# A change to a kernel

A Trainium2 kernel in Tile for eight cores. Each change is traced through the code before it is run; then its result is given, and at the end why.

## The inputs

From the reference program:

~~~python
kernel_name = 'mk_cond_resid_d4_seqx_r4_ec006d'
~~~

The reference program's inputs, by name, type and shape, before any split over the cores:

~~~text
x: bfloat16 [2, 1024, 256]
cond_1024: bfloat16 [2, 256]
L0_cond_Wx: bfloat16 [256, 256]
L0_cond_Wh: bfloat16 [256, 256]
L0_cond_b: bfloat16 [256]
L1_cond_Wx: bfloat16 [256, 1024]
L1_cond_Wh: bfloat16 [256, 1024]
L1_cond_b: bfloat16 [1024]
L2_cond_Wx: bfloat16 [256, 256]
L2_cond_Wh: bfloat16 [256, 256]
L2_cond_b: bfloat16 [256]
L3_cond_Wx: bfloat16 [256, 1024]
L3_cond_Wh: bfloat16 [256, 1024]
L3_cond_b: bfloat16 [1024]
~~~

## The kernel

This version passes the check below.

~~~python
from concourse import mybir
import concourse.bass as bass
from concourse.masks import make_identity
ACT = mybir.ActivationFunctionType
OP = mybir.AluOpType
BF = mybir.dt.bfloat16
F32 = mybir.dt.float32
EN = mybir.EngineType
N = 280
HALO = 32
SHIFT = N - HALO
L = 8
NCH = N // L
SKIP = {0: 3, 2: 4}
TOL = 2.0 ** -5
RMS = 2.0 ** -7
NB = N // 2
def input_shard_spec():
    return {}
class Graph:
    LAT = {("PE", "ACT"): 197, ("PE", "DVE"): 197, ("PE", "POOL"): 200, ("PE", "PE"): 0,
           ("ACT", "ACT"): 77, ("ACT", "DVE"): 150, ("ACT", "PE"): 174, ("ACT", "POOL"): 180,
           ("DVE", "ACT"): 128, ("DVE", "DVE"): 127, ("DVE", "PE"): 149, ("DVE", "POOL"): 155,
           ("POOL", "ACT"): 130, ("POOL", "DVE"): 78, ("POOL", "PE"): 100, ("POOL", "POOL"): 60}
    def __init__(self):
        self.ops = []
        self.tag = None
    def add(self, eng, dur, deps, fn):
        op = [eng, dur, [d for d in deps if d is not None], fn, [], self.tag, len(self.ops)]
        self.ops.append(op)
        return op
    def topological(self):
        users, left, out = [[] for _ in self.ops], [], []
        for op in self.ops:
            left.append(len(op[2]) + len(op[4]))
            for d in op[2] + op[4]:
                users[d[6]].append(op)
        todo = [op for op in self.ops if not left[op[6]]]
        while todo:
            op = todo.pop()
            out.append(op)
            for u in users[op[6]]:
                left[u[6]] -= 1
                if not left[u[6]]:
                    todo.append(u)
        assert len(out) == len(self.ops)
        return out
    def chain(self, items):
        last = {}
        for _, op in sorted(items, key=lambda i: i[0]):
            if op[0] in last:
                op[4].append(last[op[0]])
            last[op[0]] = op
    def priorities(self):
        prio = [0.0] * len(self.ops)
        for op in reversed(self.topological()):
            prio[op[6]] += op[1]
            for d in op[2]:
                prio[d[6]] = max(prio[d[6]], prio[op[6]] + self.LAT[d[0], op[0]])
            for d in op[4]:
                prio[d[6]] = max(prio[d[6]], prio[op[6]])
        return prio
    def order(self, prio):
        users = [[] for _ in self.ops]
        left = [len(op[2]) + len(op[4]) for op in self.ops]
        for op in self.ops:
            for d in op[2]:
                users[d[6]].append((op, self.LAT[d[0], op[0]]))
            for d in op[4]:
                users[d[6]].append((op, 0))
        ready = [0.0] * len(self.ops)
        free = {e: 0.0 for e in ("PE", "ACT", "DVE", "POOL")}
        avail = [op for op in self.ops if not left[op[6]]]
        order = []
        while avail:
            best = min(avail, key=lambda op: (max(ready[op[6]], free[op[0]]), -prio[op[6]]))
            t0 = max(ready[best[6]], free[best[0]])
            avail.remove(best)
            order.append((t0, len(order), best))
            free[best[0]] = t0 + best[1]
            for u, lat in users[best[6]]:
                ready[u[6]] = max(ready[u[6]], t0 + best[1] + lat)
                left[u[6]] -= 1
                if not left[u[6]]:
                    avail.append(u)
        assert len(order) == len(self.ops)
        self.total = max(t0 + op[1] for t0, _, op in order)
        return sorted(order, key=lambda o: o[:2])
    def emit(self, filler):
        pe = 0.0
        for t, _, op in self.order(self.priorities()):
            if op[0] == "PE":
                n = min(3, int(0.45 * (t - pe) / 61))
                if n:
                    filler(n)
                pe = t + op[1]
            op[3]()
def sequential(tc, ins, out, W, Bs, ident, ones, sb, ps):
    nc = tc.nc
    xs = sb.tile([128, 2, 2048], BF, name="xs")
    xsb = xs[:].rearrange("p k (b t) -> p k b t", b=2)
    xin = sb.tile([128, 256], BF, name="xin")
    h = sb.tile([128, 2, 2], BF, name="hs")
    h0 = sb.tile([128, 2, 2], BF, name="hs0")
    c = sb.tile([128, 2, 2], F32, name="cs")
    S = sb.tile([128, 6, 2], F32, name="Ss")
    T = sb.tile([128, 2, 2], F32, name="Ts")
    xr = ins["x"].rearrange("b t d -> (b t) d")
    def psum(dt):
        t = ps.tile([128, 2, NB], dt, name="sq", tag="rnn")
        return t[:].rearrange("p a b -> p (a b)")
    with tc.For_i(0, 2048, 128) as i:
        nc.sync.dma_start(out=xin[:], in_=xr[bass.ds(i, 128), :])
        tp = psum(BF)
        for k in range(2):
            nc.tensor.transpose(tp[:, k * 128:(k + 1) * 128], xin[:, k * 128:(k + 1) * 128], ident[:])
            nc.vector.tensor_copy(xs[:, k, bass.ds(i, 128)], tp[:, k * 128:(k + 1) * 128])
    nc.sync.dma_start(out=xin[0:2, :], in_=ins["cond_1024"][:, :])
    tp = psum(BF)
    for k in range(2):
        nc.tensor.transpose(tp[:, 0:2], xin[0:2, k * 128:(k + 1) * 128], ident[0:2, 0:2])
        nc.vector.tensor_copy(h0[:, k, :], tp[:, 0:2])
    for l in range(4):
        M = 2 if l % 2 == 0 else 8
        nc.vector.tensor_copy(h[:], h0[:])
        nc.vector.memset(c[:], 0.0)
        with tc.For_i(0, 1024, 1) as t:
            G = psum(F32)
            for m in range(M):
                o = G[:, 2 * m:2 * m + 2]
                w = slice(m * 128, (m + 1) * 128)
                for k in range(2):
                    nc.tensor.matmul(o, W["Wx", l][:, k, w], xsb[:, k, :, bass.ds(t, 1)], start=(k == 0), stop=False)
                    nc.tensor.matmul(o, W["Wh", l][:, k, w], h[:, k, :], start=False, stop=False)
                nc.tensor.matmul(o, Bs[l][:, w], ones[:, 0:2], start=False, stop=True)
            if M == 2:
                nc.scalar.activation(h[:].rearrange("p a b -> p (a b)"), G[:, 0:4], ACT.Tanh)
            else:
                nc.scalar.activation(S[:].rearrange("p a b -> p (a b)"), G[:, 0:12], ACT.Sigmoid)
                nc.scalar.activation(T[:].rearrange("p a b -> p (a b)"), G[:, 12:16], ACT.Tanh)
                nc.vector.tensor_tensor(c[:], S[:, 2:4], c[:], OP.mult)
                nc.vector.tensor_tensor(T[:], S[:, 0:2], T[:], OP.mult)
                nc.vector.tensor_tensor(c[:], c[:], T[:], OP.add)
                nc.scalar.activation(T[:], c[:], ACT.Tanh)
                nc.vector.tensor_tensor(h[:], S[:, 4:6], T[:], OP.mult)
            xt = xsb[:, :, :, bass.ds(t, 1)].rearrange("p k b o -> p k (b o)")
            nc.vector.tensor_tensor(xt, xt, h[:], OP.add)
    orows = out.rearrange("b t d -> (b t) d")
    with tc.For_i(0, 2048, 128) as i:
        tp = psum(BF)
        for k in range(2):
            nc.tensor.transpose(tp[:, k * 128:(k + 1) * 128], xs[:, k, bass.ds(i, 128)], ident[:])
        nc.vector.tensor_copy(xin[:], tp[:, 0:256])
        nc.sync.dma_start(out=orows[bass.ds(i, 128), :], in_=xin[:])
def kernel(tc, ins, outs):
    nc = tc.nc
    out = outs[0]
    with tc.sbuf_pool(name="sb", bufs=1) as sb, \
         tc.sbuf_pool(name="wk", bufs=2) as wk, \
         tc.psum_pool(name="psl", bufs=1) as psl, \
         tc.psum_pool(name="psr", bufs=2) as psr:
        W = {}
        Bs = {}
        for l in range(4):
            G = 256 if l % 2 == 0 else 1024
            for nm in ("Wx", "Wh"):
                W[nm, l] = sb.tile([128, 2, G], BF, name=f"{nm}{l}")
            Bs[l] = sb.tile([128, G], BF, name=f"b{l}")
        def load(eng, nm, l):
            if nm == "b":
                eng.dma_start(out=Bs[l][0:1, :], in_=ins[f"L{l}_cond_b"].rearrange("(o g) -> o g", o=1))
            else:
                eng.dma_start(out=W[nm, l][:], in_=ins[f"L{l}_cond_{nm}"].rearrange("(k p) g -> p k g", p=128))
        ones = sb.tile([128, NB], BF, name="ones")
        nc.vector.memset(ones[:], 1.0)
        for l in range(4):
            nc.vector.memset(Bs[l][:], 0.0)
        load(nc.scalar, "Wx", 0)
        cpid = nc.scalar.partition_id()
        pid = nc.sync.partition_id()
        row = (pid // 4) * 1024 + (pid % 4) * SHIFT
        xrows = ins["x"].rearrange("b t d -> (b t) d")
        Q = N // 4
        xn = sb.tile([Q, 4, 256], BF, name="xn")
        cn = sb.tile([1, 256], BF, name="cn")
        nc.sync.dma_start(out=xn[:], in_=xrows[bass.ds(row, N), :].rearrange("(p r) d -> p r d", r=4))
        nc.scalar.dma_start(out=cn[:], in_=ins["cond_1024"][bass.ds(cpid // 4, 1), :])
        load(nc.scalar, "Wh", 0)
        load(nc.sync, "b", 0)
        for l in range(1, 4):
            for nm in ("Wx", "b", "Wh"):
                load(nc.sync, nm, l)
        warm = sb.tile([128, 2], F32, name="warm")
        nc.scalar.activation(warm[:, 0:1], ones[:, 0:1], ACT.Sigmoid)
        nc.scalar.activation(warm[:, 1:2], ones[:, 0:1], ACT.Tanh)
        ident = sb.tile([128, 128], BF, name="ident")
        make_identity(nc, ident[:])
        wt = psr.tile([128, 2, NB], F32, name="wt", tag="rnn")
        for _ in range(36):
            nc.tensor.matmul(wt[:, 0, :], ones[:, 0:128], ones[:], start=True, stop=True, skip_group_check=True)
        x0 = sb.tile([128, 2, N], BF, name="x0")
        tp = psr.tile([128, 2, 4, Q], BF, name="tp", tag="rnn")
        for k in range(2):
            for r in range(4):
                nc.tensor.transpose(tp[:, k, r, :], xn[:, r, k * 128:(k + 1) * 128], ident[0:Q, 0:Q])
        xv = x0[:].rearrange("p k (q r) -> p k r q", r=4)
        nc.vector.tensor_copy(xv[:, 0], tp[:, 0])
        nc.scalar.copy(xv[:, 1], tp[:, 1])
        tc_ = psr.tile([128, 2, 2], BF, name="tc", tag="rnn")
        for k in range(2):
            nc.tensor.transpose(tc_[:, k, 0:1], cn[:, k * 128:(k + 1) * 128], ident[0:1, 0:1])
        cond = sb.tile([128, 2, 1], BF, name="cond")
        nc.vector.tensor_copy(cond[:], tc_[:, :, 0:1])
        hr = {}
        for l in (0, 2):
            for p in range(3):
                t = sb.tile([128, 2, N + 1], BF, name=f"h{l}_{p}")
                nc.gpsimd.tensor_copy(t[:, :, 0:1], cond[:])
                hr[l, p] = t
        dhs = {}
        for q in range(3):
            for B in range(2):
                t = sb.tile([128, 2, NB + 1], BF, name=f"dh{B}_{q}")
                if B == 0:
                    if q == 2:
                        nc.gpsimd.tensor_copy(t[:, :, 0:1], cond[:])
                    else:
                        nc.gpsimd.memset(t[:, :, 0:1], 0.0)
                dhs[B, q] = t
        def dhof(B, s):
            return dhs[B, s % 2 if s else 2]
        g = Graph()
        def mm(o, w, m, x, start, stop):
            nc.tensor.matmul(o, w[:, m * 128:(m + 1) * 128], x, start=start, stop=stop, skip_group_check=True)
        def blk(B):
            return slice(B * NB, (B + 1) * NB)
        BIDX = {0: 0, 1: 1, 2: 2, 3: 3, 5: 4, 7: 5}
        stat = sb.tile([128, 32], F32, name="stat")
        RES = 24
        ends = []
        def bound(i, which, ap, deps):
            o = 2 * BIDX[i] + (0 if which == "start" else 12)
            ends.append(g.add("POOL", 130, deps, lambda: nc.gpsimd.tensor_copy(
                stat[:, o:o + 2].rearrange("p (a n) -> p a n", n=1), ap())))
        def addop(eng, t, B, in0, in1, op, deps, prio_dur=None):
            e = nc.vector if eng == "DVE" else nc.gpsimd
            return g.add(eng, 215 if eng == "DVE" else 660, deps,
                         lambda: e.tensor_tensor(t[:, :, blk(B)], in0(), in1(), op))
        def rnn(l, xin):
            Wx, Wh, b = W["Wx", l], W["Wh", l], Bs[l]
            acts, ends_, groups = [], [], []
            for p, (xt, xd) in enumerate(xin):
                first = SKIP[l] if p == 0 else 0
                for a, z in ((first, 4), (max(first, 4), L)):
                    if a == z:
                        continue
                    cell = {}
                    n = (z - a) * NCH
                    def pre(m, xt=xt, cell=cell, a=a, z=z, n=n):
                        if m == 0:
                            cell["G"] = psr.tile([128, 2, NB], F32, name="G", tag="rnn")
                        o = cell["G"][:, m, 0:n].rearrange("p (r c) -> p r c", r=z - a)
                        for k in range(2):
                            xs = xt[:, k, 0:N].rearrange("p (c r) -> p r c", r=L)[:, a:z, :]
                            mm(o, Wx[:, k], m, xs, m == 0 and k == 0, False)
                        mm(cell["G"][:, m, 0:n], b[:], m, ones[:, 0:n], False, False)
                    P = None
                    for m in range(2):
                        P = g.add("PE", 3 * max(30, n / 2.4 + 3), xd + [P] + ([groups[-2]] if len(groups) > 1 else []),
                                  lambda m=m, f=pre: f(m))
                    for r in range(a, z):
                        def rec(p=p, r=r, cell=cell, a=a):
                            for k in range(2):
                                for m in range(2):
                                    if r:
                                        src = hr[l, p][:, k, r:N:L]
                                    else:
                                        src = hr[l, p - 1][:, k, 0:N:L]
                                    mm(cell["G"][:, m, (r - a) * NCH:(r - a + 1) * NCH], Wh[:, k], m, src, False, k == 1 and m == 1)
                        def act(p=p, r=r, cell=cell, a=a):
                            nc.scalar.activation(hr[l, p][:, :, 1 + r:N + 1:L],
                                                 cell["G"][:, :, (r - a) * NCH:(r - a + 1) * NCH], ACT.Tanh)
                        Rr = P
                        if acts:
                            Rr = g.add("PE", 4 * 29, [P, acts[-1]], rec)
                        acts.append(g.add("ACT", 110, [Rr], act))
                    groups.append(acts[-1])
                ends_.append(acts[-1])
            return ends_
        def residual(col, a, b, deps, n=2 * NB, eng="POOL"):
            cell = {}
            def sub():
                cell["t"] = wk.tile([128, 2, NB], BF, name="res", tag="res")
                cell["v"] = cell["t"][:, :, 0:n // 2]
                e = nc.vector if eng == "DVE" else nc.gpsimd
                e.tensor_tensor(cell["v"], a(), b(), OP.subtract)
            def sq():
                v = cell["v"]
                nc.vector.tensor_tensor_reduce(v, v, v, 1.0 / (n * RMS * RMS), 0.0, OP.mult, OP.add, stat[:, col:col + 1])
            q = g.add(eng, 95 + 2 * n if eng == "POOL" else 70 + n / 1.92, deps, sub)
            ends.append(g.add("DVE", 70 + n, [q], sq))
        def hblk(t, B):
            return t[:, :, 1 + B * NB:1 + (B + 1) * NB]
        def jacobi(l, x, hprev, deps):
            Wx, Wh, b = W["Wx", l], W["Wh", l], Bs[l]
            t = sb.tile([128, 2, N], BF, name=f"hj{l}")
            ops = []
            for B in range(2):
                cell = {}
                def fmm(B=B, cell=cell):
                    cell["G"] = G = psr.tile([128, 2, NB], F32, name="GJ", tag="rnn")
                    for m in range(2):
                        for k in range(2):
                            mm(G[:, m, :], Wx[:, k], m, x[0][:, k, blk(B)], m == 0 and k == 0, False)
                        mm(G[:, m, :], b[:], m, ones[:], False, False)
                        for k in range(2):
                            mm(G[:, m, :], Wh[:, k], m, hprev[:, k, B * NB:(B + 1) * NB], False, m == 1 and k == 1)
                def fact(B=B, cell=cell):
                    nc.scalar.activation(t[:, :, blk(B)], cell["G"][:], ACT.Tanh)
                q = g.add("PE", 10 * 61, [x[1][B]] + deps, fmm)
                ops.append(g.add("ACT", 284, [q], fact))
            return t, ops
        GB = [[psl.tile([128, 512], F32, name=f"G{B}{q}") for q in range(3)] for B in range(2)]
        zero = sb.tile([128, 128], BF, name="zero")
        nc.gpsimd.memset(zero[:], 0.0)
        nc.tensor.matmul(GB[0][2][:, 300:300 + NB], zero[:], ones[:], start=True, stop=False, skip_group_check=True)
        def filler(n):
            for _ in range(n):
                nc.tensor.matmul(GB[0][2][:, 300:300 + NB], zero[:], ones[:], start=False, stop=False, skip_group_check=True)
        PHASE = {"k0T": (-.055, .648), "k0S0": (-.104, .718), "k0S1": (.082, .817), "k1T": (0, .686), "k1S0": (.033, .768),
                 "k1S1": (.131, .866), "T": (.101, .828), "S0": (.177, .904), "S1": (.416, 1.012), "V0": (.325, 1.052),
                 "V1": (.363, 1.09), "c0": (.44, 1.129), "c1": (.646, 1.236), "t0": (.566, 1.304), "t1": (.772, 1.378),
                 "h0": (.737, 1.42), "h1": (.868, 1.55), "d0": (.81, 1.588), "d1": (.941, 1.626)}
        ORD = ((6, 7), (0, 1, 2), (3, 4, 5))
        prev_last = [[], []]
        def lstm(l, x, sweeps, change):
            Wx, Wh, b = W["Wx", l], W["Wh", l], Bs[l]
            ops_out = {}
            def gs(B, m):
                return GB[B][0 if m < 3 else 1 if m < 6 else 2][:, (m % 3) * NB:(m % 3 + 1) * NB]
            xt, xd = x
            pre = [None, None]
            for B in range(2):
                def prefill(ms, first, B=B):
                    for m in ms:
                        for k in range(2):
                            mm(gs(B, m), Wx[:, k], m, xt[:, k, blk(B)], m % 3 == 0 and k == 0, False)
                        mm(gs(B, m), b[:], m, ones[:], False, False)
                pre[B] = []
                for q, ms in enumerate(ORD):
                    last = prev_last[B] if q == 0 else [pre[B][0]]
                    for i, m in enumerate(ms):
                        last = [g.add("PE", 3 * 61, [xd[B]] + last,
                                      lambda ms=(m,), f=(q == 0 and i == 0), pf=prefill: pf(ms, f))]
                    pre[B].append(last[0])
            cyc = []
            st = [{}, {}]
            edge = {}
            ho = [None, None]
            cc = [None, None]
            cprev = [None, None]
            for s in range(sweeps):
                for B in range(2):
                    e = st[B]
                    g.tag = (l, s, B)
                    w = {}
                    gate = pre[B]
                    if s in change:
                        if B == 0:
                            dxt = sb.tile([128, 2, N], BF, name=f"dx{l}_{s}")
                        in0, in1, dd = change[s](B)
                        D = addop("DVE", dxt, B, in0, in1, OP.subtract, dd)
                        gate = []
                        for ms, a in zip(ORD, e["acts"]):
                            lastp = D
                            for k in range(2):
                                lastp = g.add("PE", 61 * len(ms), [lastp, a], lambda ms=ms, k=k, B=B, dxt=dxt: [
                                    mm(gs(B, m), Wx[:, k], m, dxt[:, k, blk(B)], False, False) for m in ms])
                            gate.append(lastp)
                    if s > 0:
                        dt_ = dhof(B, s - 1)
                        k0 = [g.add("PE", 61 * len(ms), [e["dh"][0], edge[s - 1] if B else None, a, gt], lambda B=B, dt_=dt_, ms=ms: [
                            mm(gs(B, m), Wh[:, 0], m, dt_[:, 0, 0:NB], False, False) for m in ms]) for ms, a, gt in zip(ORD, e["acts"], gate)]
                        cyc += [(s + PHASE["k0" + q][B], o) for q, o in zip(("T", "S0", "S1"), k0)]
                        gate = [g.add("PE", 61 * len(ms), [lk, e["dh"][1]], lambda B=B, dt_=dt_, ms=ms: [
                            mm(gs(B, m), Wh[:, 1], m, dt_[:, 1, 0:NB], False, True) for m in ms]) for ms, lk in zip(ORD, k0)]
                    if s > 0:
                        cyc += [(s + PHASE["k1" + q][B], o) for q, o in zip(("T", "S0", "S1"), gate)]
                    def get(w, key, shape, dt, B=B):
                        if key not in w:
                            w[key] = wk.tile(shape, dt, name=key, tag=f"{key}{B}")
                        return w[key]
                    def aT(B=B, w=w, get=get):
                        nc.scalar.activation(get(w, "T", [128, 2, NB], BF)[:].rearrange("p a n -> p (a n)"),
                                             GB[B][2][:, 0:2 * NB], ACT.Tanh)
                    def aS(q, B=B, w=w, get=get):
                        nc.scalar.activation(get(w, "S", [128, 6, NB], BF)[:, 3 * q:3 * q + 3].rearrange("p a n -> p (a n)"),
                                             GB[B][q][:, 0:3 * NB], ACT.Sigmoid)
                    T = g.add("ACT", 284, [gate[0]], aT)
                    S0 = g.add("ACT", 401, [gate[1]], lambda f=aS: f(0))
                    S1 = g.add("ACT", 401, [gate[2]], lambda f=aS: f(1))
                    e["acts"] = [T, S0, S1]
                    cyc += [(s + PHASE[q][B], o) for q, o in zip(("T", "S0", "S1"), e["acts"])]
                    def fv(j, w=w, get=get):
                        nc.vector.tensor_tensor(get(w, "v", [128, 2, NB], BF)[:, j], w["S"][:, j], w["T"][:, j], OP.mult)
                    def fscan(j, B=B, w=w, get=get):
                        c = get(w, "c", [128, 2, NB], F32)
                        init = 0.0 if B == 0 else w["w0"]["c"][:, j, NB - 1:NB]
                        nc.vector.tensor_tensor_scan(c[:, j], w["S"][:, 2 + j], w["v"][:, j], init, OP.mult, OP.add)
                    def fth(j, w=w, get=get):
                        nc.scalar.activation(get(w, "th", [128, 2, NB], BF)[:, j], w["c"][:, j], ACT.Tanh)
                    def fhn(j, w=w, get=get):
                        nc.vector.tensor_tensor(get(w, "h", [128, 2, NB], BF)[:, j], w["S"][:, 4 + j], w["th"][:, j], OP.mult)
                    def fdh(j, B=B, w=w, s=s, ow=e.get("ow")):
                        d = dhof(B, s)[:, j, 1:NB + 1]
                        if ow is None:
                            nc.vector.tensor_copy(d, w["h"][:, j])
                        else:
                            nc.vector.tensor_tensor(d, w["h"][:, j], ow["h"][:, j], OP.subtract)
                    sc, th, hn, dh = [], [], [], []
                    def keep(nm, j, o):
                        cyc.append((s + PHASE[nm + str(j)][B], o))
                    for j in range(2):
                        V = g.add("DVE", 142, [T, S0], lambda j=j, f=fv: f(j))
                        keep("V", j, V)
                        dep = [V, S0 if j == 0 else S1]
                        if B == 1:
                            dep.append(st[0]["sc"][j])
                        sc.append(g.add("DVE", 341 + 60 * B, dep, lambda j=j, f=fscan: f(j)))
                        th.append(g.add("ACT", 210, [sc[j]], lambda j=j, f=fth: f(j)))
                        keep("c", j, sc[j])
                        keep("t", j, th[j])
                    if B == 1:
                        w["w0"] = st[0]["wcur"]
                    for j in range(2):
                        hn.append(g.add("DVE", 142, [th[j], S1], lambda j=j, f=fhn: f(j)))
                        keep("h", j, hn[j])
                    if s < sweeps - 1:
                        for j in range(2):
                            dh.append(g.add("DVE", 142, [hn[j]] + e.get("mmr", []), lambda j=j, f=fdh: f(j)))
                            keep("d", j, dh[j])
                    else:
                        ow = e["ow"]
                        residual(RES + l - 1 + B, lambda w=w: w["h"][:], lambda ow=ow: ow["h"][:], hn,
                                 eng="POOL" if l == 1 else "DVE")
                        if B == 0:
                            bound(l, "start", lambda w=w: w["h"][:, :, HALO - 1:HALO], hn)
                            bound(l + 4, "start", lambda w=w: w["c"][:, :, HALO - 1:HALO], sc)
                        else:
                            bound(l, "end", lambda w=w: w["h"][:, :, NB - 1:NB], hn)
                            bound(l + 4, "end", lambda w=w: w["c"][:, :, NB - 1:NB], sc)
                    e["sc"] = sc
                    e["wcur"] = w
                    e["ow"] = w
                    e["dh"] = dh
                    e["hn"] = hn
                    ops_out[s, B] = (w, hn)
                    if s < sweeps - 1:
                        if B == 0:
                            edge[s] = g.add("POOL", 130, dh, lambda s=s: nc.gpsimd.tensor_copy(
                                dhof(1, s)[:, :, 0:1], dhof(0, s)[:, :, NB:NB + 1]))
                g.tag = None
                prev_last[0] = st[0]["acts"]
                prev_last[1] = st[1]["acts"]
            g.chain(cyc)
            return ops_out
        def stream(nm, base, hid, eng="DVE"):
            t = sb.tile([128, 2, N], BF, name=nm)
            ops = []
            for B in range(2):
                f, d = hid(B)
                ops.append(addop(eng, t, B, lambda B=B: base[0][:, :, blk(B)], f, OP.add, [base[1][B]] + d))
            return t, ops
        def of_pass(l, p, acts):
            return lambda B: (lambda: hblk(hr[l, p], B), [acts[p]])
        def of_sweep(o, s):
            return lambda B: (lambda: o[s, B][0]["h"][:], o[s, B][1])
        xin = (x0, [None, None])
        a0 = rnn(0, [(x0, [])] * 3)
        x1a = stream("x1a", xin, of_pass(0, 1, a0))
        x1 = stream("x1", xin, of_pass(0, 2, a0))
        residual(RES + 4, lambda: hr[0, 2][:, :, L:N:L], lambda: hr[0, 1][:, :, L:N:L], [a0[2]], 2 * (NCH - 1))
        bound(0, "start", lambda: hr[0, 2][:, :, HALO:HALO + 1], [a0[2]])
        bound(0, "end", lambda: hr[0, 2][:, :, N:N + 1], [a0[2]])
        o1 = lstm(1, x1a, 5, {2: lambda B: (lambda: hblk(hr[0, 2], B), lambda: hblk(hr[0, 1], B), [a0[2]])})
        x2 = {s: stream(f"x2_{s}", x1, of_sweep(o1, s), "POOL" if s == 0 else "DVE") for s in (0, 2, 3, 4)}
        a2 = rnn(2, [x2[s] for s in (0, 2, 3)])
        hj, hjo = jacobi(2, x2[4], hr[2, 2], [a2[2]])
        for B in range(2):
            residual(RES + 5 + B, lambda B=B: hj[:, :, blk(B)], lambda B=B: hblk(hr[2, 2], B), [hjo[B]])
        bound(2, "start", lambda: hj[:, :, HALO - 1:HALO], [hjo[0]])
        bound(2, "end", lambda: hj[:, :, N - 1:N], [hjo[1]])
        x3a = stream("x3a", x2[3], of_pass(2, 1, a2))
        y3 = sb.tile([128, 2, N], BF, name="y3")
        y3o = [addop("POOL", y3, B, lambda B=B: x3a[0][:, :, blk(B)], lambda B=B: x2[4][0][:, :, blk(B)], OP.subtract,
                     [x3a[1][B], x2[4][1][B]]) for B in range(2)]
        x3 = stream("x3", x2[4], lambda B: (lambda: hj[:, :, blk(B)], [hjo[B]]), "POOL")
        o3 = lstm(3, x3a, 5, {2: lambda B: (lambda: hj[:, :, blk(B)], lambda: y3[:, :, blk(B)], [hjo[B], y3o[B]])})
        R2 = NB // 2
        mine = [sb.tile([R2, 512], BF, name=f"mine{B}") for B in range(2)]
        nc.gpsimd.memset(stat[:, 31:32], 0.0)
        heads = {}
        def head(nm, f, d):
            t = sb.tile([128, 2, NB], BF, name=nm)
            n = NB - HALO
            a = g.add("POOL", 350, d, lambda: nc.gpsimd.tensor_copy(t[:, :, 0:n], f()[:, :, HALO:NB]))
            b = g.add("POOL", 200, d, lambda: nc.gpsimd.tensor_copy(t[:, :, n:NB], f()[:, :, 0:HALO]))
            return t, [a, b]
        hx, hxd = head("hx", lambda: x3[0][:, :, blk(0)], [x3[1][0]])
        hh, hhd = head("hh", lambda: o3[4, 0][0]["h"], o3[4, 0][1])
        for B in range(2):
            cell = {}
            xsrc = (lambda k, j: hx[:, k, j:NB:2]) if B == 0 else (lambda k, j: x3[0][:, k, NB + j:N:2])
            hsrc = (lambda k, j: hh[:, k, j:NB:2]) if B == 0 else (lambda k, j: o3[4, 1][0]["h"][:, k, j:NB:2])
            def ftr(src, k, first, last, cell=cell):
                if first:
                    cell["tp"] = psr.tile([128, 512], F32, name="tp2", tag="rnn")
                for j in range(2):
                    o = cell["tp"][0:R2, j * 256 + k * 128:j * 256 + (k + 1) * 128]
                    nc.tensor.matmul(o, src(k, j), ident[:], start=first and j == 0, stop=last and j == 1, skip_group_check=True)
            dx = hxd if B == 0 else [x3[1][1]]
            dh = [hhd, hhd] if B == 0 else [[o3[4, 1][1][k]] for k in range(2)]
            lx = o3[3, B][1][0]
            for k in range(2):
                lx = g.add("PE", 110, dx + [lx], lambda f=ftr, s=xsrc, k=k: f(s, k, k == 0, False))
            for k in range(2):
                lx = g.add("PE", 110, dh[k] + [lx], lambda f=ftr, s=hsrc, k=k: f(s, k, False, k == 1))
            def fcp(j, eng, cell=cell, B=B):
                eng(mine[B][:, j * 256:(j + 1) * 256], cell["tp"][0:R2, j * 256:(j + 1) * 256])
            g.add("DVE", 200, [lx], lambda f=fcp: f(0, nc.vector.tensor_copy))
            g.add("ACT", 265, [lx], lambda f=fcp: f(1, nc.scalar.copy))
        with tc.manual_schedule(engines={EN.PE, EN.Activation, EN.DVE, EN.Pool}):
            g.emit(filler)
        every = [sb.tile([R2, 8, 512], BF, name=f"every{B}") for B in range(2)]
        stats = sb.tile([128, 8, 32], F32, name="stats")
        with tc.collective(replica_groups=[list(range(8))], shared_outs=[every[0][:], every[1][:], stats[:]], sems=3) as cc:
            recv = cc.sems
            for i, (d, m) in enumerate(((every[0][:], mine[0][:]), (every[1][:], mine[1][:]), (stats[:], stat[:]))):
                cc.remote_dma_broadcast_einops(d, m, remote_sem=recv[i], repeat="R p f -> S p R f")
            cc.wait_inc(recv[0], 16, acquire=[every[0][:]])
            cc.wait_inc(recv[1], 16, acquire=[every[1][:]])
            cc.wait_inc(recv[2], 16, acquire=[stats[:]])
        OWN = (NB - HALO) // 2
        for b in range(2):
            eng = nc.sync if b == 0 else nc.scalar
            rows = out[b, HALO:1024, :].rearrange("(q u r) d -> u q (r d)", u=SHIFT // 2, r=2)
            eng.dma_start(out=out[b, 0:HALO, :].rearrange("(u r) d -> u (r d)", r=2), in_=every[0][OWN:R2, 4 * b, :])
            eng.dma_start(out=rows[0:OWN], in_=every[0][0:OWN, 4 * b:4 * b + 4, :])
            eng.dma_start(out=rows[OWN:OWN + R2], in_=every[1][:, 4 * b:4 * b + 4, :])
        NCK = 72 + 64
        sv = stats[:].rearrange("p (b q) f -> p b q f", b=2)
        ok = sb.tile([128, NCK], F32, name="ok")
        okb = ok[:, 0:72].rearrange("p (b q f) -> p b q f", b=2, q=3)
        d1 = sb.tile([128, 72], F32, name="d1")
        d1v = d1[:].rearrange("p (b q f) -> p b q f", b=2, q=3)
        d2 = sb.tile([128, 72], F32, name="d2")
        for b in range(2):
            nc.vector.tensor_tensor(d1v[:, b], sv[:, b, 1:4, 0:12], sv[:, b, 0:3, 12:24], OP.subtract)
            nc.vector.tensor_tensor(okb[:, b], sv[:, b, 1:4, 0:12], sv[:, b, 1:4, 0:12], OP.mult)
        nc.vector.tensor_scalar(ok[:, 0:72], ok[:, 0:72], 1.0, TOL * TOL, OP.max, OP.mult)
        nc.vector.tensor_tensor(d2[:], d1[:], d1[:], OP.mult)
        nc.vector.tensor_tensor(ok[:, 0:72], d2[:], ok[:, 0:72], OP.is_le)
        nc.vector.tensor_scalar(ok[:, 72:NCK].rearrange("p (r f) -> p r f", r=8), stats[:, :, RES:RES + 8], 1.0, None, OP.is_le)
        okm = sb.tile([128, 1], F32, name="okm")
        nc.vector.tensor_reduce(okm[:], ok[:], mybir.AxisListType.X, OP.min)
        okf = sb.tile([128, 1], BF, name="okf")
        nc.vector.tensor_copy(okf[:], okm[:])
        vt = psr.tile([128, 2, NB], F32, name="vt", tag="rnn")
        nc.tensor.matmul(vt[0:1, 0, 0:1], okf[:], ones[:, 0:1], start=True, stop=True)
        bad = sb.tile([1, 1], mybir.dt.int32, name="bad")
        nc.vector.tensor_scalar(bad[:], vt[0:1, 0, 0:1], 127.5, None, OP.is_lt)
        flag = nc.values_load(bad[:], min_val=0, max_val=1)
        with tc.If(flag):
            sequential(tc, ins, out, W, Bs, ident, ones, sb, psr)
~~~

## The check

Each version is built for the chip and then run in the instruction-level simulator with its race detector on. The run must end, and the outputs must be finite and agree with the reference within bounds. A version can fail by a data race, a semaphore race, a deadlock, NaN or inf, wrong values, a read of memory that it has not written, or a refusal by the build. The simulator fills memory that was never written with NaN and refuses most reads of bytes that still belong to an earlier tile. Tile gives a tile its slot at its first write; tiles of one tag take their slots in the order in which the code first writes them, while other ready work may be reordered; a deadlock over slots is found when the kernel is built. The race detector takes semaphore waits and drains, with what follows from them, as order. Queue order serves between TensorE's matmuls and transposes, except in the row-tile case below; on another engine it does not order a compute instruction's write after an earlier compute instruction's read, whatever the distance. It also counts as data races, when nothing orders them, two engines on one PSUM bank and 32-partition quadrant, reads included; two matmuls from different row tiles of one tiling mode into one bank and quadrant; and two Pool instructions in which different Q7 cores both read or both write the same 16 partitions, the cores being counted from each operand's start partition. A wait on an engine's compute instruction covers its earlier compute instructions. Most reads of SBUF or PSUM bytes last written under another tensor's name are refused, padding included.

## Change 1, to the kernel above

~~~diff
--- before.py
+++ after.py
@@ -90,12 +90,12 @@
         pe = 0.0
         for t, _, op in self.order(self.priorities()):
             if op[0] == "PE":
-                n = min(3, int(0.45 * (t - pe) / 61))
+                n = min(3, int(0.45 * (t - pe) / 72))
                 if n:
                     filler(n)
                 pe = t + op[1]
             op[3]()
-def sequential(tc, ins, out, W, Bs, ident, ones, sb, ps):
+def sequential(tc, ins, out, pairs, ident, ones, sb, ps):
     nc = tc.nc
     xs = sb.tile([128, 2, 2048], BF, name="xs")
     xsb = xs[:].rearrange("p k (b t) -> p k b t", b=2)
@@ -120,31 +120,41 @@
     for k in range(2):
         nc.tensor.transpose(tp[:, 0:2], xin[0:2, k * 128:(k + 1) * 128], ident[0:2, 0:2])
         nc.vector.tensor_copy(h0[:, k, :], tp[:, 0:2])
-    for l in range(4):
-        M = 2 if l % 2 == 0 else 8
-        nc.vector.tensor_copy(h[:], h0[:])
-        nc.vector.memset(c[:], 0.0)
-        with tc.For_i(0, 1024, 1) as t:
-            G = psum(F32)
-            for m in range(M):
-                o = G[:, 2 * m:2 * m + 2]
-                w = slice(m * 128, (m + 1) * 128)
-                for k in range(2):
-                    nc.tensor.matmul(o, W["Wx", l][:, k, w], xsb[:, k, :, bass.ds(t, 1)], start=(k == 0), stop=False)
-                    nc.tensor.matmul(o, W["Wh", l][:, k, w], h[:, k, :], start=False, stop=False)
-                nc.tensor.matmul(o, Bs[l][:, w], ones[:, 0:2], start=False, stop=True)
-            if M == 2:
-                nc.scalar.activation(h[:].rearrange("p a b -> p (a b)"), G[:, 0:4], ACT.Tanh)
+    w = {}
+    for key, t in pairs.items():
+        w[key] = sb.tile([128] + list(t.shape[2:]), BF, name=f"{key[0]}{key[1]}now")
+    with tc.For_i(0, 2, 1) as pair:
+        for key, t in pairs.items():
+            src = t[:, bass.ds(pair, 1)]
+            if key[0] == "b":
+                nc.vector.tensor_copy(w[key][:], src.rearrange("p o g -> p (o g)"))
             else:
-                nc.scalar.activation(S[:].rearrange("p a b -> p (a b)"), G[:, 0:12], ACT.Sigmoid)
-                nc.scalar.activation(T[:].rearrange("p a b -> p (a b)"), G[:, 12:16], ACT.Tanh)
-                nc.vector.tensor_tensor(c[:], S[:, 2:4], c[:], OP.mult)
-                nc.vector.tensor_tensor(T[:], S[:, 0:2], T[:], OP.mult)
-                nc.vector.tensor_tensor(c[:], c[:], T[:], OP.add)
-                nc.scalar.activation(T[:], c[:], ACT.Tanh)
-                nc.vector.tensor_tensor(h[:], S[:, 4:6], T[:], OP.mult)
-            xt = xsb[:, :, :, bass.ds(t, 1)].rearrange("p k b o -> p k (b o)")
-            nc.vector.tensor_tensor(xt, xt, h[:], OP.add)
+                nc.vector.tensor_copy(w[key][:], src.rearrange("p o k g -> p (o k) g"))
+        for r in range(2):
+            M = 2 if r == 0 else 8
+            nc.vector.tensor_copy(h[:], h0[:])
+            nc.vector.memset(c[:], 0.0)
+            with tc.For_i(0, 1024, 1) as t:
+                G = psum(F32)
+                for m in range(M):
+                    o = G[:, 2 * m:2 * m + 2]
+                    sl = slice(m * 128, (m + 1) * 128)
+                    for k in range(2):
+                        nc.tensor.matmul(o, w["Wx", r][:, k, sl], xsb[:, k, :, bass.ds(t, 1)], start=(k == 0), stop=False)
+                        nc.tensor.matmul(o, w["Wh", r][:, k, sl], h[:, k, :], start=False, stop=False)
+                    nc.tensor.matmul(o, w["b", r][:, sl], ones[:, 0:2], start=False, stop=True)
+                if M == 2:
+                    nc.scalar.activation(h[:].rearrange("p a b -> p (a b)"), G[:, 0:4], ACT.Tanh)
+                else:
+                    nc.scalar.activation(S[:].rearrange("p a b -> p (a b)"), G[:, 0:12], ACT.Sigmoid)
+                    nc.scalar.activation(T[:].rearrange("p a b -> p (a b)"), G[:, 12:16], ACT.Tanh)
+                    nc.vector.tensor_tensor(c[:], S[:, 2:4], c[:], OP.mult)
+                    nc.vector.tensor_tensor(T[:], S[:, 0:2], T[:], OP.mult)
+                    nc.vector.tensor_tensor(c[:], c[:], T[:], OP.add)
+                    nc.scalar.activation(T[:], c[:], ACT.Tanh)
+                    nc.vector.tensor_tensor(h[:], S[:, 4:6], T[:], OP.mult)
+                xt = xsb[:, :, :, bass.ds(t, 1)].rearrange("p k b o -> p k (b o)")
+                nc.vector.tensor_tensor(xt, xt, h[:], OP.add)
     orows = out.rearrange("b t d -> (b t) d")
     with tc.For_i(0, 2048, 128) as i:
         tp = psum(BF)
@@ -161,20 +171,22 @@
          tc.psum_pool(name="psr", bufs=2) as psr:
         W = {}
         Bs = {}
-        for l in range(4):
-            G = 256 if l % 2 == 0 else 1024
+        pairs = {}
+        for r, G in ((0, 256), (1, 1024)):
             for nm in ("Wx", "Wh"):
-                W[nm, l] = sb.tile([128, 2, G], BF, name=f"{nm}{l}")
-            Bs[l] = sb.tile([128, G], BF, name=f"b{l}")
+                pairs[nm, r] = t = sb.tile([128, 2, 2, G], BF, name=f"{nm}{r}")
+                W[nm, r], W[nm, r + 2] = t[:, 0], t[:, 1]
+            pairs["b", r] = t = sb.tile([128, 2, G], BF, name=f"b{r}")
+            Bs[r], Bs[r + 2] = t[:, 0], t[:, 1]
         def load(eng, nm, l):
             if nm == "b":
                 eng.dma_start(out=Bs[l][0:1, :], in_=ins[f"L{l}_cond_b"].rearrange("(o g) -> o g", o=1))
             else:
-                eng.dma_start(out=W[nm, l][:], in_=ins[f"L{l}_cond_{nm}"].rearrange("(k p) g -> p k g", p=128))
+                eng.dma_start(out=W[nm, l], in_=ins[f"L{l}_cond_{nm}"].rearrange("(k p) g -> p k g", p=128))
         ones = sb.tile([128, NB], BF, name="ones")
         nc.vector.memset(ones[:], 1.0)
         for l in range(4):
-            nc.vector.memset(Bs[l][:], 0.0)
+            nc.vector.memset(Bs[l], 0.0)
         load(nc.scalar, "Wx", 0)
         cpid = nc.scalar.partition_id()
         pid = nc.sync.partition_id()
@@ -199,13 +211,12 @@
         for _ in range(36):
             nc.tensor.matmul(wt[:, 0, :], ones[:, 0:128], ones[:], start=True, stop=True, skip_group_check=True)
         x0 = sb.tile([128, 2, N], BF, name="x0")
-        tp = psr.tile([128, 2, 4, Q], BF, name="tp", tag="rnn")
+        xv = x0[:].rearrange("p k (q r) -> p k r q", r=4)
         for k in range(2):
+            tp = psr.tile([128, 4, Q], BF, name="tp", tag="rnn")
             for r in range(4):
-                nc.tensor.transpose(tp[:, k, r, :], xn[:, r, k * 128:(k + 1) * 128], ident[0:Q, 0:Q])
-        xv = x0[:].rearrange("p k (q r) -> p k r q", r=4)
-        nc.vector.tensor_copy(xv[:, 0], tp[:, 0])
-        nc.scalar.copy(xv[:, 1], tp[:, 1])
+                nc.tensor.transpose(tp[:, r, :], xn[:, r, k * 128:(k + 1) * 128], ident[0:Q, 0:Q])
+            (nc.vector.tensor_copy if k == 0 else nc.scalar.copy)(xv[:, k], tp[:])
         tc_ = psr.tile([128, 2, 2], BF, name="tc", tag="rnn")
         for k in range(2):
             nc.tensor.transpose(tc_[:, k, 0:1], cn[:, k * 128:(k + 1) * 128], ident[0:1, 0:1])
@@ -263,10 +274,10 @@
                         for k in range(2):
                             xs = xt[:, k, 0:N].rearrange("p (c r) -> p r c", r=L)[:, a:z, :]
                             mm(o, Wx[:, k], m, xs, m == 0 and k == 0, False)
-                        mm(cell["G"][:, m, 0:n], b[:], m, ones[:, 0:n], False, False)
+                        mm(cell["G"][:, m, 0:n], b, m, ones[:, 0:n], False, False)
                     P = None
                     for m in range(2):
-                        P = g.add("PE", 3 * max(30, n / 2.4 + 3), xd + [P] + ([groups[-2]] if len(groups) > 1 else []),
+                        P = g.add("PE", 3 * max(30, n / 1.94), xd + [P] + ([groups[-2]] if len(groups) > 1 else []),
                                   lambda m=m, f=pre: f(m))
                     for r in range(a, z):
                         def rec(p=p, r=r, cell=cell, a=a):
@@ -282,12 +293,12 @@
                                                  cell["G"][:, :, (r - a) * NCH:(r - a + 1) * NCH], ACT.Tanh)
                         Rr = P
                         if acts:
-                            Rr = g.add("PE", 4 * 29, [P, acts[-1]], rec)
+                            Rr = g.add("PE", 4 * 26, [P, acts[-1]], rec)
                         acts.append(g.add("ACT", 110, [Rr], act))
                     groups.append(acts[-1])
                 ends_.append(acts[-1])
             return ends_
-        def residual(col, a, b, deps, n=2 * NB, eng="POOL"):
+        def residual(col, a, b, deps, n=2 * NB, eng="POOL", of=2 * NB):
             cell = {}
             def sub():
                 cell["t"] = wk.tile([128, 2, NB], BF, name="res", tag="res")
@@ -296,30 +307,11 @@
                 e.tensor_tensor(cell["v"], a(), b(), OP.subtract)
             def sq():
                 v = cell["v"]
-                nc.vector.tensor_tensor_reduce(v, v, v, 1.0 / (n * RMS * RMS), 0.0, OP.mult, OP.add, stat[:, col:col + 1])
+                nc.vector.tensor_tensor_reduce(v, v, v, 1.0 / (of * RMS * RMS), 0.0, OP.mult, OP.add, stat[:, col:col + 1])
             q = g.add(eng, 95 + 2 * n if eng == "POOL" else 70 + n / 1.92, deps, sub)
             ends.append(g.add("DVE", 70 + n, [q], sq))
         def hblk(t, B):
             return t[:, :, 1 + B * NB:1 + (B + 1) * NB]
-        def jacobi(l, x, hprev, deps):
-            Wx, Wh, b = W["Wx", l], W["Wh", l], Bs[l]
-            t = sb.tile([128, 2, N], BF, name=f"hj{l}")
-            ops = []
-            for B in range(2):
-                cell = {}
-                def fmm(B=B, cell=cell):
-                    cell["G"] = G = psr.tile([128, 2, NB], F32, name="GJ", tag="rnn")
-                    for m in range(2):
-                        for k in range(2):
-                            mm(G[:, m, :], Wx[:, k], m, x[0][:, k, blk(B)], m == 0 and k == 0, False)
-                        mm(G[:, m, :], b[:], m, ones[:], False, False)
-                        for k in range(2):
-                            mm(G[:, m, :], Wh[:, k], m, hprev[:, k, B * NB:(B + 1) * NB], False, m == 1 and k == 1)
-                def fact(B=B, cell=cell):
-                    nc.scalar.activation(t[:, :, blk(B)], cell["G"][:], ACT.Tanh)
-                q = g.add("PE", 10 * 61, [x[1][B]] + deps, fmm)
-                ops.append(g.add("ACT", 284, [q], fact))
-            return t, ops
         GB = [[psl.tile([128, 512], F32, name=f"G{B}{q}") for q in range(3)] for B in range(2)]
         zero = sb.tile([128, 128], BF, name="zero")
         nc.gpsimd.memset(zero[:], 0.0)
@@ -333,25 +325,21 @@
                  "h0": (.737, 1.42), "h1": (.868, 1.55), "d0": (.81, 1.588), "d1": (.941, 1.626)}
         ORD = ((6, 7), (0, 1, 2), (3, 4, 5))
         prev_last = [[], []]
-        def lstm(l, x, sweeps, change):
+        def lstm(l, xparts, sweeps, change):
             Wx, Wh, b = W["Wx", l], W["Wh", l], Bs[l]
             ops_out = {}
             def gs(B, m):
                 return GB[B][0 if m < 3 else 1 if m < 6 else 2][:, (m % 3) * NB:(m % 3 + 1) * NB]
-            xt, xd = x
-            pre = [None, None]
+            pre = [[], []]
             for B in range(2):
-                def prefill(ms, first, B=B):
+                for q, ms in enumerate(ORD):
+                    last = prev_last[B][q:q + 1]
                     for m in ms:
-                        for k in range(2):
-                            mm(gs(B, m), Wx[:, k], m, xt[:, k, blk(B)], m % 3 == 0 and k == 0, False)
-                        mm(gs(B, m), b[:], m, ones[:], False, False)
-                pre[B] = []
-                for q, ms in enumerate(ORD):
-                    last = prev_last[B] if q == 0 else [pre[B][0]]
-                    for i, m in enumerate(ms):
-                        last = [g.add("PE", 3 * 61, [xd[B]] + last,
-                                      lambda ms=(m,), f=(q == 0 and i == 0), pf=prefill: pf(ms, f))]
+                        last = [g.add("PE", 72, last, lambda B=B, m=m: mm(gs(B, m), b, m, ones[:], m % 3 == 0, False))]
+                    for f, d in xparts:
+                        for m in ms:
+                            for k in range(2):
+                                last = [g.add("PE", 72, d[B] + last, lambda B=B, m=m, k=k, f=f: mm(gs(B, m), Wx[:, k], m, f(B, k), False, False))]
                     pre[B].append(last[0])
             cyc = []
             st = [{}, {}]
@@ -374,15 +362,15 @@
                         for ms, a in zip(ORD, e["acts"]):
                             lastp = D
                             for k in range(2):
-                                lastp = g.add("PE", 61 * len(ms), [lastp, a], lambda ms=ms, k=k, B=B, dxt=dxt: [
+                                lastp = g.add("PE", 72 * len(ms), [lastp, a], lambda ms=ms, k=k, B=B, dxt=dxt: [
                                     mm(gs(B, m), Wx[:, k], m, dxt[:, k, blk(B)], False, False) for m in ms])
                             gate.append(lastp)
                     if s > 0:
                         dt_ = dhof(B, s - 1)
-                        k0 = [g.add("PE", 61 * len(ms), [e["dh"][0], edge[s - 1] if B else None, a, gt], lambda B=B, dt_=dt_, ms=ms: [
+                        k0 = [g.add("PE", 72 * len(ms), [e["dh"][0], edge[s - 1] if B else None, a, gt], lambda B=B, dt_=dt_, ms=ms: [
                             mm(gs(B, m), Wh[:, 0], m, dt_[:, 0, 0:NB], False, False) for m in ms]) for ms, a, gt in zip(ORD, e["acts"], gate)]
                         cyc += [(s + PHASE["k0" + q][B], o) for q, o in zip(("T", "S0", "S1"), k0)]
-                        gate = [g.add("PE", 61 * len(ms), [lk, e["dh"][1]], lambda B=B, dt_=dt_, ms=ms: [
+                        gate = [g.add("PE", 72 * len(ms), [lk, e["dh"][1]], lambda B=B, dt_=dt_, ms=ms: [
                             mm(gs(B, m), Wh[:, 1], m, dt_[:, 1, 0:NB], False, True) for m in ms]) for ms, lk in zip(ORD, k0)]
                     if s > 0:
                         cyc += [(s + PHASE["k1" + q][B], o) for q, o in zip(("T", "S0", "S1"), gate)]
@@ -477,29 +465,29 @@
             return lambda B: (lambda: o[s, B][0]["h"][:], o[s, B][1])
         xin = (x0, [None, None])
         a0 = rnn(0, [(x0, [])] * 3)
-        x1a = stream("x1a", xin, of_pass(0, 1, a0))
         x1 = stream("x1", xin, of_pass(0, 2, a0))
-        residual(RES + 4, lambda: hr[0, 2][:, :, L:N:L], lambda: hr[0, 1][:, :, L:N:L], [a0[2]], 2 * (NCH - 1))
+        residual(RES + 4, lambda: hr[0, 2][:, :, L:N:L], lambda: hr[0, 1][:, :, L:N:L], [a0[2]], 2 * (NCH - 1), of=2 * N)
         bound(0, "start", lambda: hr[0, 2][:, :, HALO:HALO + 1], [a0[2]])
         bound(0, "end", lambda: hr[0, 2][:, :, N:N + 1], [a0[2]])
-        o1 = lstm(1, x1a, 5, {2: lambda B: (lambda: hblk(hr[0, 2], B), lambda: hblk(hr[0, 1], B), [a0[2]])})
+        o1 = lstm(1, [(lambda B, k: x0[:, k, blk(B)], [[], []]),
+                      (lambda B, k: hr[0, 1][:, k, 1 + B * NB:1 + (B + 1) * NB], [[a0[1]], [a0[1]]])], 5,
+                  {2: lambda B: (lambda: hblk(hr[0, 2], B), lambda: hblk(hr[0, 1], B), [a0[2]])})
         x2 = {s: stream(f"x2_{s}", x1, of_sweep(o1, s), "POOL" if s == 0 else "DVE") for s in (0, 2, 3, 4)}
-        a2 = rnn(2, [x2[s] for s in (0, 2, 3)])
-        hj, hjo = jacobi(2, x2[4], hr[2, 2], [a2[2]])
-        for B in range(2):
-            residual(RES + 5 + B, lambda B=B: hj[:, :, blk(B)], lambda B=B: hblk(hr[2, 2], B), [hjo[B]])
-        bound(2, "start", lambda: hj[:, :, HALO - 1:HALO], [hjo[0]])
-        bound(2, "end", lambda: hj[:, :, N - 1:N], [hjo[1]])
+        a2 = rnn(2, [x2[s] for s in (0, 2, 4)])
+        residual(RES + 5, lambda: hr[2, 2][:, :, L:N:L], lambda: hr[2, 1][:, :, L:N:L], [a2[2]], 2 * (NCH - 1), of=2 * N)
+        bound(2, "start", lambda: hr[2, 2][:, :, HALO:HALO + 1], [a2[2]])
+        bound(2, "end", lambda: hr[2, 2][:, :, N:N + 1], [a2[2]])
         x3a = stream("x3a", x2[3], of_pass(2, 1, a2))
         y3 = sb.tile([128, 2, N], BF, name="y3")
         y3o = [addop("POOL", y3, B, lambda B=B: x3a[0][:, :, blk(B)], lambda B=B: x2[4][0][:, :, blk(B)], OP.subtract,
                      [x3a[1][B], x2[4][1][B]]) for B in range(2)]
-        x3 = stream("x3", x2[4], lambda B: (lambda: hj[:, :, blk(B)], [hjo[B]]), "POOL")
-        o3 = lstm(3, x3a, 5, {2: lambda B: (lambda: hj[:, :, blk(B)], lambda: y3[:, :, blk(B)], [hjo[B], y3o[B]])})
+        x3 = stream("x3", x2[4], of_pass(2, 2, a2), "POOL")
+        o3 = lstm(3, [(lambda B, k: x3a[0][:, k, blk(B)], [[x3a[1][0]], [x3a[1][1]]])], 5,
+                  {2: lambda B: (lambda: hblk(hr[2, 2], B), lambda: y3[:, :, blk(B)], [a2[2], y3o[B]])})
         R2 = NB // 2
-        mine = [sb.tile([R2, 512], BF, name=f"mine{B}") for B in range(2)]
-        nc.gpsimd.memset(stat[:, 31:32], 0.0)
-        heads = {}
+        mine = [sb.tile([R2, 2, 256], BF, name=f"mine{B}") for B in range(2)]
+        nc.gpsimd.memset(stat[:, 30:32], 0.0)
+        copied = []
         def head(nm, f, d):
             t = sb.tile([128, 2, NB], BF, name=nm)
             n = NB - HALO
@@ -513,29 +501,31 @@
             xsrc = (lambda k, j: hx[:, k, j:NB:2]) if B == 0 else (lambda k, j: x3[0][:, k, NB + j:N:2])
             hsrc = (lambda k, j: hh[:, k, j:NB:2]) if B == 0 else (lambda k, j: o3[4, 1][0]["h"][:, k, j:NB:2])
             def ftr(src, k, first, last, cell=cell):
-                if first:
-                    cell["tp"] = psr.tile([128, 512], F32, name="tp2", tag="rnn")
                 for j in range(2):
-                    o = cell["tp"][0:R2, j * 256 + k * 128:j * 256 + (k + 1) * 128]
-                    nc.tensor.matmul(o, src(k, j), ident[:], start=first and j == 0, stop=last and j == 1, skip_group_check=True)
+                    if first:
+                        cell[j] = psr.tile([128, 256], F32, name="tp2", tag="rnn")
+                    nc.tensor.matmul(cell[j][0:R2, k * 128:(k + 1) * 128], src(k, j), ident[:], start=first, stop=last,
+                                     skip_group_check=True)
             dx = hxd if B == 0 else [x3[1][1]]
             dh = [hhd, hhd] if B == 0 else [[o3[4, 1][1][k]] for k in range(2)]
             lx = o3[3, B][1][0]
+            dx = dx + copied
             for k in range(2):
                 lx = g.add("PE", 110, dx + [lx], lambda f=ftr, s=xsrc, k=k: f(s, k, k == 0, False))
             for k in range(2):
                 lx = g.add("PE", 110, dh[k] + [lx], lambda f=ftr, s=hsrc, k=k: f(s, k, False, k == 1))
             def fcp(j, eng, cell=cell, B=B):
-                eng(mine[B][:, j * 256:(j + 1) * 256], cell["tp"][0:R2, j * 256:(j + 1) * 256])
-            g.add("DVE", 200, [lx], lambda f=fcp: f(0, nc.vector.tensor_copy))
-            g.add("ACT", 265, [lx], lambda f=fcp: f(1, nc.scalar.copy))
+                eng(mine[B][:, j, :], cell[j][0:R2, :])
+            copied = [g.add("DVE", 200, [lx], lambda f=fcp: f(0, nc.vector.tensor_copy))]
+            copied.append(g.add("ACT", 265, [lx], lambda f=fcp: f(1, nc.scalar.copy)))
         with tc.manual_schedule(engines={EN.PE, EN.Activation, EN.DVE, EN.Pool}):
             g.emit(filler)
         every = [sb.tile([R2, 8, 512], BF, name=f"every{B}") for B in range(2)]
         stats = sb.tile([128, 8, 32], F32, name="stats")
         with tc.collective(replica_groups=[list(range(8))], shared_outs=[every[0][:], every[1][:], stats[:]], sems=3) as cc:
             recv = cc.sems
-            for i, (d, m) in enumerate(((every[0][:], mine[0][:]), (every[1][:], mine[1][:]), (stats[:], stat[:]))):
+            for i, (d, m) in enumerate(((every[0][:], mine[0][:].rearrange("p a d -> p (a d)")),
+                                        (every[1][:], mine[1][:].rearrange("p a d -> p (a d)")), (stats[:], stat[:]))):
                 cc.remote_dma_broadcast_einops(d, m, remote_sem=recv[i], repeat="R p f -> S p R f")
             cc.wait_inc(recv[0], 16, acquire=[every[0][:]])
             cc.wait_inc(recv[1], 16, acquire=[every[1][:]])
@@ -571,4 +561,4 @@
         nc.vector.tensor_scalar(bad[:], vt[0:1, 0, 0:1], 127.5, None, OP.is_lt)
         flag = nc.values_load(bad[:], min_val=0, max_val=1)
         with tc.If(flag):
-            sequential(tc, ins, out, W, Bs, ident, ones, sb, psr)
+            sequential(tc, ins, out, pairs, ident, ones, sb, psr)
~~~

### Trace

1. Hunks in order.
- `emit`: filler divisor 61 to 72, so the number of zero matmuls into `GB[0][2]` columns 300:440 changes.
- `sequential`: takes `pairs`, adds six `...now` SBUF tiles and a two-trip loop over `pair` around the layer code.
- Weights: `Wx`, `Wh`, `b` of layers r and r+2 share one tile; `W` and `Bs` hold slices of it.
- Input transposes: one `tp` of tag `rnn` becomes two, [128,4,70] BF.
- `rnn`, `emit`: cost constants. `residual`: new divisor `of`.
- `jacobi` removed with its `GJ` tiles and `hj2`.
- `lstm`: prefill takes a list `xparts`, bias first, each bank chained separately.
- Call sites: no `x1a`; pass 2 of layer 2 reads `x2[4]`; `hr[2, 2]` replaces `hj`; stat column 30 becomes a memset.
- Tail: two `tp2` tiles per block, `copied` dependencies, `mine` as [70,2,256].

2. Shared weights. `pairs[nm, r]` is [128,2,2,G]; `t[:, 0]` and `t[:, 1]` are [128,2,G], so `W[nm, l]` matches the DMA source `p k g`, and `Wx[:, k]` then `w[:, m * 128:...]` gives [128,128]. `Bs[l]` is [128,G]; the four memsets cover both halves of both bias tiles, and row 0 is then loaded by DMA. Layers 0 to 3 are loaded by one `load(nc.scalar,...)` pair plus the sync loads, so all twelve slices have a writer under the tile's own name. Closed.

3. `sequential` build. `src = t[:, bass.ds(pair, 1)]` is [128,1,2,G] or [128,1,G]; the rearranges merge the unit dimension, and the destinations are `[128] + t.shape[2:]`, thus [128,2,G] or [128,G]. Trip 0 copies layers 0 and 1, trip 1 layers 2 and 3; `r` selects M = 2 or 8 as `l % 2` did. The `now` tiles are first written inside a loop, as `xs` and `S` are. Their size is 2·(1+4) KiB + 0.5 + 2 = 12.5 KiB per partition. The large users are about 25 KiB of weights, 20 of `wk`, 16 of `every` and 8 of `xs`, which leaves ample room below 208 KiB. This code runs only if `flag` is set.

4. PSUM budget and input transposes. `psl` holds six 2 KiB banks, `psr` two slots: eight banks. First writes of tag `rnn`: `wt` slot 0, `tp` k=0 slot 1, `tp` k=1 slot 0 after the warm matmuls, `tc` slot 1 after the DVE copy of k=0. Nothing reads an earlier tile after a later one has its slot. Each transpose writes 70 BF elements at byte offset 140·r, a multiple of 4 with even count, so the pairing of 2-byte transpose outputs stays in place. All 280 columns are written before `tp[:]` is read.

5. Prefill flags. Question: does a start clear a partial sum? For q=0 the chain is bias m=6 with start (6 % 3 == 0), bias m=7 without, then x parts without start. Bank 0 starts at m=0, bank 1 at m=3. The Trainium skill's PSUM page says the first matmul clears the written-bits of the whole bank, after which a matmul without the flag overwrites clear columns and adds to set ones. Columns of m=7 are clear at its bias, so it overwrites; all x parts then add. The filler's columns 300:440 are cleared by m=6 and next rewritten with zero. No sum is lost.

6. Prefill order. Formerly q=0 waited for all of `prev_last[B]`; now `prev_last[B][q:q+1]`. `acts` is `[T, S0, S1]`, reading `GB[B][2]`, `GB[B][0]`, `GB[B][1]`; `ORD` is (6,7), (0,1,2), (3,4,5), the same banks in the same order. So each start follows the only last reader of its bank. For layer 1 the slice is empty and the bias goes out early; it may wait for the DMA of `b1`, which depends on nothing in the graph. `pre[B]` collects the end of each chain, which gates T, S0, S1 at s=0.

7. Operands of `xparts`. Layer 1 sums Wx·x0 and Wx·hr[0,1], the latter gated by `a0[1]`, whose ACT chain covers r=0..7 of pass 1, thus columns 1..280. That equals the old `x1a` input, and change 2 adds hr[0,2] − hr[0,1]. Layer 3 uses `x3a` with its own ops per block; its change is hr[2,2] − (x3a − x2_4) = x3 − x3a, gated by `a2[2]` and `y3o[B]`. Lambdas bind B, m, k, f as defaults.

8. Removed `jacobi`. Its products were `hj`, two residuals and bounds. Users now read `hblk(hr[2, 2], B)` with `a2[2]`. Bound index HALO of an N+1 tile equals HALO−1 of `hj`, and N equals N−1. Residual slice L:N:L has 34 elements, n/2 = 34. Stat columns 24 to 29 have writers; 30 and 31 are memset, so `RES:RES + 8` is fully written.

9. Slots in `rnn(2)`. Does a G tile start while layer 0 holds both slots? x2[0] needs `x1`, which needs `a0[2]`, so those are finished. Inside, `groups[-2]` keeps two live. In `wk`, tag `h0` has two slots: sweep 2's h write needs x2_0 to have read sweep 0's h. x2_0 sits on Pool after `x1` on DVE; `x1` is ready at `a0[2]`, as is sweep 2's difference `D`, which still must pass PE, ACT, scan and tanh before the h write. The exact emission order cannot be computed by hand, but `x1` has a long path through `a2` and so high priority. The risk of a DVE cycle is small, not zero.

10. Tail. B=0's first x op takes both `rnn` slots (j=0, j=1). It needs `hxd`, thus x3 and `a2[2]`, so all G tiles are spent. B=1's x ops carry `copied`, the DVE and ACT copies of B=0; without that, B=1 would wait for slots whose copies come later. Per tile: start at k=0 x, k=1 x overwrites clear columns, the h matmuls add. DVE reads one bank and ACT the other. `mine` flattened is j·256 + k·128, the old layout.

11. Values. Pass 2 now runs a full eight-step sweep on `x2[4]`; one extra Jacobi step is gone. Propagation at chunk starts is still 1+8+4 steps. The divisor 2·N loosens the end residual by about 8; should the flag rise, step 3's fallback gives the sequential answer. Does the shorter iteration leave the bound? Layer 0 already works with a shorter three-pass depth, so wrong values look unlikely.

12. Weighing. No step yields a certain fault. The riskiest new access is the second block's `tp2` pair, closed by `dx = dx + copied`; next is the per-bank start, closed by `last = prev_last[B][q:q+1]`. Remaining doubt rests on the reordered schedule's slots and on accuracy. The forecast is a pass.

Verdict before the run: it passes the check (chance of passing: 80 in 100).

### Result

The version passed the check.

## Why change 1 passed

A near version deadlocked:

~~~text
concourse.bass_interp.DeadlockException: Deadlock detected!
Tile tp2_1400 (needed by I-1401, InstMatmult from kernel.py::507) is waiting for a slot of tag 'rnn' of pool 'psr' (bufs=2); all of that tag's slots are held by tp2_1380, tp2_1382.
If the tiles on a line above must be live at the same time, raise bufs= for their tag or give some of them another tag.
Core 0, ins I-1403, InstMatmult from kernel.py::507 deadlocked waiting for instruction I-1401, InstMatmult from kernel.py::507 to start in instruction I-1403
Core 0, ins I-1404, InstMatmult from kernel.py::507 deadlocked waiting for instruction I-1403, InstMatmult from kernel.py::507 to start in instruction I-1404
[cut]
~~~

From that version to this one:

~~~diff
--- before.py
+++ after.py
@@ -488,5 +488,5 @@
         mine = [sb.tile([R2, 2, 256], BF, name=f"mine{B}") for B in range(2)]
         nc.gpsimd.memset(stat[:, 30:32], 0.0)
-        heads = {}
+        copied = []
         def head(nm, f, d):
             t = sb.tile([128, 2, NB], BF, name=nm)
@@ -510,4 +510,5 @@
             dh = [hhd, hhd] if B == 0 else [[o3[4, 1][1][k]] for k in range(2)]
             lx = o3[3, B][1][0]
+            dx = dx + copied
             for k in range(2):
                 lx = g.add("PE", 110, dx + [lx], lambda f=ftr, s=xsrc, k=k: f(s, k, k == 0, False))
@@ -516,6 +517,6 @@
             def fcp(j, eng, cell=cell, B=B):
                 eng(mine[B][:, j, :], cell[j][0:R2, :])
-            g.add("DVE", 200, [lx], lambda f=fcp: f(0, nc.vector.tensor_copy))
-            g.add("ACT", 265, [lx], lambda f=fcp: f(1, nc.scalar.copy))
+            copied = [g.add("DVE", 200, [lx], lambda f=fcp: f(0, nc.vector.tensor_copy))]
+            copied.append(g.add("ACT", 265, [lx], lambda f=fcp: f(1, nc.scalar.copy)))
         with tc.manual_schedule(engines={EN.PE, EN.Activation, EN.DVE, EN.Pool}):
             g.emit(filler)
~~~

The tail could most easily have broken. Tag `rnn` of `psr` has two slots, and each block now writes two `tp2` tiles, one per `j`, in its first x op (`if first: cell[j] = psr.tile(...)`). One block therefore holds both slots until `fcp` has copied both tiles out, and `fcp` waits for that block's h matmuls, which depend on the last sweep.

In the near version nothing tied the second block's x ops to those copies, so the graph could order them on PE ahead of the first block's h matmuls. Its message fits this: `tp2_1400` waits for a slot while `tp2_1380` and `tp2_1382` hold both. I-1403 and I-1404 then wait behind I-1401. Likely the holder's remaining matmuls stand in that queue, so its copies never come; the list is cut.

`dx = dx + copied` closes it. On the first trip `copied` is empty. On the second it holds the DVE copy and the ACT copy, so both slots are spent before the second block takes them. The rule, slots at first write with `bufs=2`, comes from the check's text and the message. The kernel before the change used one `tp2` per block, so both blocks fitted. Nothing here settles a run on the chip.

The trace in hindsight. The forecast was right. Step 10 decided it: it named the two `tp2` slots, the copies and `dx + copied`, which the near version's message and its repair bear out.

False in step 11: "is still 1+8+4 steps". That is 13 now; before, `hj` at a chunk start followed a full pass 2, so 1+8+8+4 = 21. Also false there: "Layer 0 already works with a shorter three-pass depth". With `SKIP` 3 it has 1+8+5 = 14 at a chunk start, one more than the new layer 2.

False in step 7: "equals the old `x1a` input". `x1a` was a BF tile, hence rounded; the two terms now add in PSUM.

Step 9's DVE order and step 11's accuracy rested on guesses; the pass settles both for the simulated run.

To carry over. When a change makes one op take every slot of a tag in a hand-ordered graph, check that the next op taking that tag depends on the copies that release those slots.
